# A change to a kernel

A Trainium2 kernel in raw Bass. Each change is traced through the code before it is run; then its result is given, and at the end why.

## The inputs

From the reference program:

~~~python
kernel_name = 'mk_decoder_preln_d1_seqx_r8_245d09'
~~~

The reference program's inputs, by name, type and shape:

~~~text
x: float32 [8, 256, 128]
ctx_1024: float32 [8, 512, 128]
mask_Bx1xSxS2_bf1: bool [8, 1, 256, 512]
L0_attn_Wq: float32 [128, 128]
L0_attn_Wk: float32 [128, 128]
L0_attn_Wv: float32 [128, 128]
L0_attn_Wo: float32 [128, 128]
L0_xattn_Wq: float32 [128, 128]
L0_xattn_bq: float32 [128]
L0_xattn_Wk: float32 [128, 128]
L0_xattn_bk: float32 [128]
L0_xattn_Wv: float32 [128, 128]
L0_xattn_bv: float32 [128]
L0_xattn_Wo: float32 [128, 128]
L0_xattn_bo: float32 [128]
L0_ffn_keys: float32 [16, 128]
L0_ffn_w1: float32 [16, 512, 128]
L0_ffn_b1: float32 [16, 512]
L0_ffn_w2: float32 [16, 128, 512]
L0_ffn_b2: float32 [16, 128]
L0_ffn_rw: float32 [16, 128]
L0_ffn_rb: float32 [16]
~~~

## The kernel

This version passes the check below. Parts that the changes do not touch are left out, as marked.

~~~python
from contextlib import ExitStack
import numpy as np
import concourse.bass as bass
from concourse import mybir
F32 = mybir.dt.float32
F32R = mybir.dt.float32r
BF16 = mybir.dt.bfloat16
U8 = mybir.dt.uint8
ALU = mybir.AluOpType
ACT = mybir.ActivationFunctionType
AX = mybir.AxisListType.X
P = 128
B, N, D = 8, 256, 128
M = 512
H, HD = 16, 8
TN, TM = N // P, M // P
NT = B * TN
R, G = 4, H // 4
GP = G // 2
E, TOPK, FF = 16, 4, 512
FC = FF // P
CAP = B * N
SLOTS = 256
TILES = (B * N * TOPK + E * (SLOTS - 1)) // SLOTS
RW = D + 2
EPS = 1e-5
BIG = float(2.0 ** 100)
# ... lines 28 to 31 left out
def wait(eng, sem, value, apart=None):
    if not isinstance(value, int) or value > 0:
        eng.wait_ge(sem, value)
        if apart is not None:
            eng.sem_inc(apart, 1)
# ... lines 37 to 57 left out
def decoder_block(nc, a, out):
    with ExitStack() as ctx:
        def sb(name, shape, dt=F32):
            return ctx.enter_context(nc.sbuf_tensor(name, shape, dt))
        def sem(name):
            return ctx.enter_context(nc.semaphore(name))
        X = sb("X", [P, NT, D])
        ident = sb("ident", [P, P])
        ident_bf = sb("ident_bf", [P, P], BF16)
        ident_r = sb("ident_r", [P, P], F32R)
        sel = sb("sel", [P, R * 9])
# ... lines 69 to 73 left out
        rec = sb("rec", [P, TN, H])
        On = sb("On", [P, TN, D])
        OnT = sb("OnT", [P, N])
        OT = sb("OT", [P, 2, N])
        HIq = sb("HIq", [P, NT, D], F32R)
        LOq = sb("LOq", [P, NT, D])
        rows = nc.dram_tensor("rows", ((E + 1) * CAP, RW), F32, kind="Internal").ap()
        picks = nc.dram_tensor("picks", (TOPK * CAP + TILES * SLOTS, D), F32, kind="Internal").ap()
        def arena(phase):
            top = ctx.enter_context(ExitStack())
            return top, lambda name, shape, dt=F32: top.enter_context(
                nc.sbuf_tensor(f"{phase}_{name}", [P] + list(shape), dt))
        def ps(name, shape):
            return ctx.enter_context(nc.psum_tensor(name, [P] + shape, F32))
        slot = [ps(f"slot{i}", [2, 512]) for i in range(2)]
        tps = [ps(f"tps{i}", [512]) for i in range(2)]
        ops = ps("ops", [2, N])
        bps = ps("bps", [512])
# ... lines 92 to 106 left out
        r_rdy, on_rdy, ont_rdy, s_done = sem("r_rdy"), sem("on_rdy"), sem("ont_rdy"), sem("s_done")
# ... lines 108 to 137 left out
        YR, ZR, FR, VW = 24, 16, 4, 9
# ... lines 139 to 141 left out
        at = [0]
# ... lines 143 to 159 left out
        UQ, UK = sS("UQ", [TN, H, 32], F32R), sS("UK", [TN, H, 32], F32R)
        GQ, GK = sS("GQ", [TN, H, 8], F32R), sS("GK", [TN, 4 * (H * 8 + 8)], F32R)
        UQT, UKT = sS("UQT", [2, G, N], F32R), sS("UKT", [2, G, N], F32R)
        GQT, GKT = sS("GQT", [2, N], F32R), sS("GKT", [2, 4, N], F32R)
# ... lines 164 to 167 left out
        S_ITEMS = ("UK01", "UK23", "GK01", "GK23", "UQ01", "UQ23", "GQ")
# ... lines 169 to 183 left out
        def over_base(n):
            b_at[0] += n
            return BASE[:, b_at[0] - n:b_at[0]]
        XNx = over_base(NT * D).rearrange("p (t d) -> p t d", t=NT)
        xnTx = over_base(NT * P)
# ... lines 189 to 195 stand in the diff
        keysT, rwT, rb_b = sB("keysT", [E]), sB("rwT", [E]), sB("rb", [E])
        kw, ksq, lc = sB("kw", [E]), sB("ksq", [E]), sB("lc", [E])
        ones, ones_bf, tri_bf = sB("ones", [P]), sB("ones_bf", [P], BF16), sB("tri_bf", [P], BF16)
# ... lines 199 to 204 left out
        ROW = sB("ROW", [2, TN, TOPK, RW])
        XT3 = sB("XT3", [TN * P])
        VE, R0, RT_, RSTD = (sB(n, [TN]) for n in ("VE", "R0", "RTMP", "RSTD"))
        LG = sB("LG", [TN, E])
# ... lines 209 to 212 left out
        IDX = sB("IDX", [2, TN, TOPK], U32)
# ... lines 214 to 217 left out
        AT_I = sB("AT_I", [TN, TOPK], I32)
        PAST, PASTN, MAPF, MAPI = sB("PAST", [E]), sB("PASTN", [E]), sB("MAPF", [4]), sB("MAPI", [2], I32)
        def sub_arena(phase):
            top = ctx.enter_context(ExitStack())
# ... lines 222 to 228 stand in the diff
        KFT = sX("KFT", [2, G, M], F32R)
        VX = sX("VX", [2, TM, H, VW])
        M8, MT8 = sX("M8", [2, TN, M], U8), sX("MT8", [2, TM, N], U8)
        MB, MBT = sX("MB", [2, TN, M], BF16), sX("MBT", [2, TM, N], BF16)
        MX = sX("MX", [TN, H])
        WR = 8
        W = sX("W", [WR, TM, N])
        OTX = sX("OT", [2, 2, N])
        VST = sX("VST", [TM, D])
# ... lines 238 to 241 left out
        c_in, m_in, mt_in = ([sem(f"{n}_in{i}") for i in range(2)] for n in ("c", "m", "mt"))
        t_full, t_act, t_dve = sem("t_full"), sem("t_act"), sem("t_dve")
        k_rdy, kf_rdy, qf_rdy, q2_rdy = sem("k_rdy"), sem("kf_rdy"), sem("qf_rdy"), sem("q2_rdy")
        qmax_rdy, rec_rdy = sem("qmax_rdy"), sem("rec_rdy")
        mb_rdy, mbt_rdy, vx_rdy = sem("mb_rdy"), sem("mbt_rdy"), sem("vx_rdy")
        mx_full = [sem(f"mx_full{i}") for i in range(2)]
        mx_rdy, e_full, e_rdy = sem("mx_rdy"), sem("e_full"), sem("e_rdy")
        pv_done, xo_rdy = sem("pv_done"), sem("xo_rdy")
# ... lines 250 to 263 left out
        rw_in, rt_const, kw_rdy = sem("rw_in"), sem("rt_const"), sem("kw_rdy")
# ... lines 265 to 270 left out
        sent = [sem(f"sent{i}") for i in range(2)]
# ... lines 272 to 277 left out
        z_in = [sem(f"z_in{i}") for i in range(TB)]
        z_sum, out_done = sem("z_sum"), sem("out_done")
        HS = H
# ... lines 281 to 298 stand in the diff
            return [((n, b + d), hs) for n, d, hs in T_LOOP if 0 <= b + d < B]
        T_ORDER = (list(T_FIRST) + list(T_NEXT) + [(x, "t") for b in range(B) for x, _ in t_loop(b)]
                   + [(x, "t") for x in T_TAIL])
        T_AT = {x: i for i, (x, _) in enumerate(T_ORDER)}
# ... lines 303 to 305 left out
        def t_emptied(*x):
            return t_count(T_AT[x])
        def t_bank(*x):
            return BANKS[T_ORDER[T_AT[x]][1]]
# ... lines 310 to 312 left out
        def normal_rows(eng, c):
            p = c % 2
            eng.wait_ge(rs_rdy, c + 1)
            wait(eng, sent[p], 16 * TN * TOPK * (c // 2))
# ... lines 317 to 324 left out
        def _(sp):
            x_t = a["x"].rearrange("b (t p) d -> p (b t) d", p=P)
            for q in range(4):
                sp.dma_start(X[:, 4 * q:4 * q + 4, :], x_t[:, 4 * q:4 * q + 4, :]).then_inc(x_in, 16)
            for j, n in enumerate(WEIGHTS[:3]):
                sp.dma_start(wqkv[:, j * D:(j + 1) * D], a[n]).then_inc(w_in, 16)
            sp.dma_start(wo_s[:, :], a["woT_s"]).then_inc(w_in, 16)
            sp.wait_ge(blank_rdy, 1)
            for e in range(E + 1):
                sp.dma_start(rows[e * CAP:(e + 1) * CAP, :].rearrange("(n p i) c -> p n (i c)", p=P, i=2),
                             blank[:, :, :].rearrange("p i c -> p (i c)").unsqueeze(1)
                             .broadcast_to([P, CAP // SLOTS, 2 * RW])).then_inc(fill_done, 16)
            sp.wait_ge(pv_full, R * G * (B - 1))
            sp.dma_start(wq_x[:, :], a["wqT_x"]).then_inc(wx_in, 16)
            sp.dma_start(wkv_x[:, 0:D], a["wkT_x"]).then_inc(wx_in, 16)
            sp.dma_start(wkv_x[:, D:2 * D], a["wvT_x"]).then_inc(wx_in, 16)
            sp.dma_start(wo_x[:, :], a["woT_x"]).then_inc(wx_in, 16)
# ... lines 342 to 352 stand in the diff
                sp.dma_start(dst, src).then_inc(rw_in, 16)
            w2_t = a["w2T"].rearrange("e (c p) d -> e p c d", p=P)
            def load_w2(e):
                sp.dma_start(W2[:, e * FC * D:(e + 1) * FC * D].rearrange("p (c d) -> p c d", c=FC), w2_t[e]
                             ).then_inc(w2_in, 16)
# ... lines 358 to 365 stand in the diff
                sp.dma_start(MT8[:, p], mT_t[c]).then_inc(mt_in[p], 16)
                if c == 1:
                    sp.wait_ge(q_prep, 1)
                if 1 <= c < 5:
                    for e in range(4 * c - 4, 4 * c):
                        sp.dma_start(W1[:, e * FF:(e + 1) * FF], a["w1T"][e]).then_inc(w1_in, 16)
                        if e < 12:
                            load_w2(e)
            sp.wait_ge(*t_emptied("proj", B - 1))
            for e in range(12, E):
                load_w2(e)
            sp.wait_ge(pv_done, R * G * B)
            sp.dma_start(B2B[:, :], a["b2"].rearrange("e d -> (e d)").partition_broadcast(P)).then_inc(b2_in, 16)
            sp.wait_ge(map_rdy, 1)
            for s in sent:
                sp.wait_ge(s, 16 * TN * TOPK * (B // 2))
            for t in range(TILES):
                s = t % NR
                wait(sp, rout[s], 32 * (t // NR))
                at = sp.value_load(MAPI[t:t + 1, 1:2], min_val=0, max_val=(E + 1) * CAP - SLOTS)
# ... lines 386 to 398 left out
        def _(g):
# ... lines 400 to 464 left out
            for p in range(2):
                ch.step(g.memset(VX[:, p, :, :, 8:9], 1.0))
            ch.sync()
# ... lines 468 to 473 stand in the diff
                cols, hs = slice(64 * half, 64 * half + 64), slice(8 * half, 8 * half + 8)
                for tt in range(TN):
                    for f, src in ((0, HQ), (8, HQ), (16, LOq)):
# ... lines 477 to 479 left out
            def k_features(c):
                if c:
                    g.wait_ge(t_full, T_AT["k3", c - 1] + 1)
                g.wait_ge(k_rdy, c * 2 + 2)
                g.tensor_copy(KF[:, :, :, 0:8], heads(KV[:, :, :])).then_inc(kf_rdy, 1)
                g.wait_ge(kf_rdy, c * 3 + 1)
                g.tensor_copy(KF[:, :, :, 16:24], KF[:, :, :, 0:8]).then_inc(kf_rdy, 1)
# ... lines 487 to 492 stand in the diff
            k_features(1)
            q_features(1, 0)
            ch.step(g.memset(ones[:, :], 1.0))
# ... lines 496 to 502 left out
            ch.step(g.iota(PAD[:], pattern=[[SLOTS, TILES], [1, 2]], base=TOPK * CAP, channel_multiplier=2))
            ch.link(g.iota(part_i[:, :], pattern=[[0, 1]], base=0, channel_multiplier=1))
            for dst, src in ((iota_f, iota_i), (step_f, step_i), (first_f, first_i), (part_f, part_i), (NEXT, first_i)):
                ch.step(g.tensor_copy(dst[:, :], src[:, :]))
# ... lines 507 to 513 stand in the diff
                g.wait_ge(at_rdy, c + 1)
                g.tensor_copy(ROW[:, p, :, :, D], AT_I[:]).then_inc(row_id, 1)
                g.wait_ge(row_id, c + 1)
                g.wait_ge(idx_rdy, c + 1)
# ... lines 518 to 540 stand in the diff
                g.wait_ge(y_rdy2, t + 1)
                for i in range(2):
                    g.indirect_dma_start(out=picks[:, :], out_offset=bass.IndirectOffsetOnAxis(
                        ap=GOAL[:, s, i:i + 1], axis=0), in_=ROUT[:, s, i, :], in_offset=None).then_inc(rout[s], 16)
        @block.scalar
        def _(act):
# ... lines 547 to 549 left out
            for t in range(0, NT, 2):
                act.wait_ge(qkv_full, t + 1)
                act.copy(QKV[:, t, :], tps[0][:, 0:3 * D]).then_inc(qkv_even, 1)
# ... lines 553 to 557 left out
            act.copy(HIq[:], QKV[:, :, 0:D]).then_inc(hi_rdy, 1)
            act.activation(HIk[:], QKV[:, :, D:2 * D], ACT.Copy, scale=-2.0).then_inc(hi_rdy, 1)
            act.copy(VF[:, :, :, 0:8], QKV[:, :, 2 * D:3 * D].rearrange("p t (h d) -> p t h d", d=HD)).then_inc(hi_rdy, 1)
            def item_copy(b, n):
# ... lines 562 to 567 left out
                src = tps[n % 2]
                if S_ITEMS[n] == "GQ":
                    act.copy(GQT[:, p], src[:, 0:N]).then_inc(s_tused, 1)
                else:
                    dst = {"UK": UKT, "GK": GKT, "UQ": UQT}[S_ITEMS[n][0:2]]
# ... lines 573 to 638 left out
                item_copy(b + 2, 3)
                out_copy(b, 0)
# ... lines 641 to 649 stand in the diff
                else:
                    half = 2 * int(n[1])
                    dst = QFT if n[0] == "q" else QFT2
                    ins = act.copy(dst[:, half:half + 2, :], src.rearrange("p (g n) -> p g n", g=2))
                ins.then_inc(t_act, 1)
            def weights_x(b, hs):
                u, j = hs // 2, hs % 2
                k = b * HS + hs
                act.wait_ge(e_full, 2 * (k + 1))
                wait(act, pv_done, R * (b * G + u // 2 - 1))
                at = 2 * u % WR
                act.activation(W[:, at:at + 2, 2 * j:2 * j + 2, :].rearrange("p h t n -> p h (t n)"),
# ... lines 662 to 670 stand in the diff
                act.wait_ge(lnv_rdy, c + 1)
                act.activation(R0[:, :], R0[:, :], ACT.Exp, scale=-0.5).then_inc(r0_rdy, 1)
            def pick_weights(c):
# ... lines 674 to 700 stand in the diff
            t_copy("n3", B - 1)
            pick_weights(B - 1)
            act.preload_act_table_set("gelu_and_others")
            def x_high(t):
                act.wait_ge(rows_full, t + 1)
                wait(act, h_full, 2 * (t - 1))
                act.copy(xTh[:, t % 2, :], tps[t % 2][:, 0:SLOTS]).then_inc(x_hi, 1)
            def stage_high(t):
                e = act.value_load(MAPI[t:t + 1, 0:1], min_val=0, max_val=E - 1)
                wait(act, h_full, 2 * (t - 1))
                act.copy(W1h[:, t % 2, :], W1[:, bass.ds(e * FF, FF)]).then_inc(w1_high, 1)
                return e
            def gelus(t, e):
                for c in range(FC):
                    if c == 0:
                        wait(act, y_full, t - 1)
# ... lines 717 to 723 left out
            at = stage_high(0)
            x_high(0)
            for t in range(TILES):
# ... lines 727 to 730 left out
                at = after
# ... lines 732 to 738 left out
        def _(pe):
# ... lines 740 to 750 left out
            def s_item(b, n):
# ... lines 752 to 756 left out
                dst = tps[n % 2]
# ... lines 758 to 762 left out
                else:
                    src = UK if what[1] == "K" else UQ
# ... lines 765 to 801 left out
            def turn(b, q):
# ... lines 803 to 830 left out
            for b in range(B + 2):
                product(b - 2, 2)
                product(b - 2, 3)
                for h in range(H):
# ... lines 835 to 848 left out
                    if h == 13:
                        turn(b - 1, 0)
# ... lines 851 to 865 stand in the diff
                    pe.wait_ge(kf_rdy, c * 3 + 3)
                    for t in range(TM):
                        ins = pe.transpose(dst.bitcast(F32R)[:, t * P:(t + 1) * P],
                                           KF[:, t, R * g:R * (g + 1), :].rearrange("p h f -> p (h f)"), ident_r[:, :])
                elif n in ("q0", "q1", "s0", "s1"):
                    half = int(n[1])
                    if n[0] == "q":
                        pe.wait_ge(qf_rdy, (c * 2 + half + 1) * 6)
                    else:
                        pe.wait_ge(q2_rdy, c * 2 + half + 1)
# ... lines 876 to 880 left out
                elif n == "ks":
                    pe.wait_ge(kw_rdy, 2)
                    pe.wait_ge(rt_const, 1)
                    ins = pe.matmul(dst[:, 0:E], ones[:, :], ksq[:, :], start=True, stop=True)
                elif n == "n3":
# ... lines 886 to 906 stand in the diff
                    if c:
                        pe.wait_ge(pick_rdy, c)
                        pe.matmul(bps[:, N:N + E], tri_bf[:, :], PK[:, 0, :], start=True, stop=True)
                        pe.matmul(bps[:, N + E:N + 2 * E], tri_bf[:, :], PK[:, 1, :], start=True, stop=False)
                        pe.matmul(bps[:, N + E:N + 2 * E], ones_bf[:, :], PK[:, 0, :], start=False, stop=True)
                        pe.matmul(bps[:, N + 2 * E:N + 3 * E], ones_bf[:, :], PK[:, 0, :], start=True, stop=False)
                        ins = pe.matmul(bps[:, N + 2 * E:N + 3 * E], ones_bf[:, :], PK[:, 1, :], start=False, stop=True)
                else:
                    for tt in range(TN):
# ... lines 916 to 921 stand in the diff
                if hs % 4 == 0:
                    pe.wait_ge(*t_emptied(f"k{hs // 4}", c))
                if hs % 8 == 0:
                    pe.wait_ge(*t_emptied(f"q{hs // 8}", c))
                for i in range(2):
                    h = h0 + i
                    g, r = h // R, slice(32 * (h % R), 32 * (h % R) + 24)
                    wait(pe, mx_rdy, 2 * n - 1 + i)
                    pe.matmul(tps[i][:, :], QFT[r, g, t * P:(t + 1) * P], KFT[r, c % 2, g, :],
                              start=True, stop=True).then_inc(mx_full[i], 1)
            def scores_x(b, hs):
                u, j = hs // 2, hs % 2
                k, g, p = b * HS + hs, u // 2, b % 2
                E = E_BANKS[k % 2]
                if hs == 0:
                    pe.wait_ge(mbt_rdy, b + 1)
                if hs % 8 == 0:
                    pe.wait_ge(*t_emptied(f"s{hs // 8}", b))
                wait(pe, e_rdy, k - 1)
# ... lines 941 to 943 left out
                for tt in range(2):
# ... lines 945 to 947 left out
                    for i in range(2):
                        r = 32 * ((2 * u + i) % R)
                        ins = pe.matmul(E[:, i, tt * N:(tt + 1) * N], KFT[r:r + 32, p, g, t * P:(t + 1) * P],
# ... lines 951 to 971 stand in the diff
            ln_tensor(pe, XNx, 1)
            pe.wait_ge(*t_emptied("kv1", 0))
            for q in range(4):
                pe.wait_ge(xt_rdy, 4 + q + 1)
                wait(pe, qx_used, q - 1)
# ... lines 977 to 987 left out
            for bank in ROUND[:4]:
                pe.wait_ge(*t_count(max(i for i, x in enumerate(T_NEXT) if x[1] == bank) + len(T_FIRST)))
            for b in range(B):
# ... lines 991 to 1006 stand in the diff
                s = t % NR
                pe.wait_ge(rin[s], 16 * (t // NR + 1))
                wait(pe, x_lo, t - 1)
# ... lines 1010 to 1012 left out
            def hidden(t):
                pe.wait_ge(x_lo, t + 1)
                pe.wait_ge(w1_low, t + 1)
                wait(pe, h_rdy, FC * (t - 1))
# ... lines 1017 to 1050 left out
        def _(dve):
# ... lines 1052 to 1056 left out
            Q, K = (QKV[:, :, j * D:(j + 1) * D] for j in range(2))
# ... lines 1058 to 1096 left out
            def back_at(b, k):
                if not 0 <= b < B:
                    return
                if k == 0:
                    dve.wait_ge(turn_full, 2 * b + 2)
                    o = bps[:, 0:2 * 144].rearrange("p (a n) -> p a n", n=9)
                    dve.reciprocal(rec[:].rearrange("p t h -> p (t h)"), o[:, :, 8]).then_inc(r_rdy, 1)
                    dve.wait_ge(r_rdy, b + 1)
                    dve.tensor_tensor(On[:].rearrange("p t (h d) -> p (t h) d", d=HD), o[:, :, 0:8],
                                      rec[:].rearrange("p t h -> p (t h)").unsqueeze(2).broadcast_to([P, TN * H, HD]),
                                      ALU.mult).then_inc(on_rdy, 1)
                elif k == 1:
                    dve.wait_ge(tr_full, b + 1)
                    dve.tensor_copy(OnT[:, :], bps[:, 0:N]).then_inc(ont_rdy, 1)
                else:
                    dve.wait_ge(pj_full, b + 1)
                    xb = X[:, bass.ts(b, TN), :]
                    dve.tensor_tensor(xb, bps[:, 0:N].rearrange("p (t d) -> p t d", t=TN), xb,
                                      ALU.add).then_inc(s_done, 1)
# ... lines 1116 to 1179 left out
            def keys_values(name, c):
                n = int(name[2])
                dve.wait_ge(t_full, T_AT[name, c] + 1)
                if n == 0:
                    wait(dve, kf_rdy, c * 3)
                    wait(dve, vx_rdy, c)
                src = t_bank(name, c).rearrange("p (t c) -> p t c", c=2 * D)
                dve.tensor_tensor(KV[:, 2 * n:2 * n + 2, :], src[:, :, 0:D],
                                  bkv_x[:, 0:D].unsqueeze(1).broadcast_to([P, 2, D]), ALU.add).then_inc(k_rdy, 1)
                dve.tensor_tensor(VST[:, 2 * n:2 * n + 2, :], src[:, :, D:2 * D],
                                  bkv_x[:, D:2 * D].unsqueeze(1).broadcast_to([P, 2, D]), ALU.add).then_inc(t_dve, 1)
# ... lines 1191 to 1201 stand in the diff
                if hs == 0:
                    dve.wait_ge(mb_rdy, c + 1)
                for i in range(2):
                    wait(dve, mx_rdy, 2 * n + i - 1)
# ... lines 1206 to 1209 left out
            def shift(c, half):
                hs = slice(8 * half, 8 * half + 8)
                dve.wait_ge(mx_rdy, c * (2 * H) + H * (half + 1))
                dve.wait_ge(t_full, T_AT[("q0", "q1")[half], c] + 1)
                dve.tensor_scalar(QF[:, :, hs, 24], MX[:, :, hs], -1.0, None,
                                  ALU.mult).then_inc(qmax_rdy, 1)
# ... lines 1216 to 1226 stand in the diff
                for t in range(TN * c, TN * c + TN):
                    rch.step(dve.bn_stats(bn_st[:, t, :], X[:, t, :]))
                rch.sync()
# ... lines 1230 to 1233 left out
            def refine(c):
                dve.wait_ge(r0_rdy, c + 1)
                wait(dve, row_rdy, TN * c)
                rch.link(dve.tensor_tensor(RT_[:, :], R0[:, :], R0[:, :], ALU.mult))
                rch.link(dve.tensor_tensor(RT_[:, :], RT_[:, :], VE[:, :], ALU.mult))
                rch.link(dve.tensor_scalar(RT_[:, :], RT_[:, :], -0.5, 1.5, ALU.mult, ALU.add))
                dve.tensor_tensor(RSTD[:, :], R0[:, :], RT_[:, :], ALU.mult).then_inc(rs_rdy, 1)
# ... lines 1241 to 1249 stand in the diff
                for tt in range(TN):
                    rch.step(dve.max_index(TOPI[:, tt, :], TOP[:, tt, :], LG[:, tt, :]))
# ... lines 1252 to 1257 stand in the diff
                                               TOPF[:, tt, 0:TOPK].unsqueeze(2).broadcast_to([P, TOPK, E]), ALU.is_equal))
                rch.sync()
                for tt in range(TN):
                    rch.step(dve.tensor_reduce(PKF[:, tt, :], EQ[:, tt].rearrange("p j e -> p e j"), AX, ALU.add))
                rch.sync()
                dve.tensor_copy(PK[:], PKF[:]).then_inc(pick_rdy, 1)
            def weigh(c):
                dve.wait_ge(x4_rdy, c + 1)
                rch.link(dve.tensor_reduce(SM[:, :], EX4[:, :, :], AX, ALU.add))
                rch.link(dve.reciprocal(RS[:, :], SM[:, :]))
                dve.tensor_tensor(ROW[:, c % 2, :, :, D + 1], EX4[:, :, :], RS[:, :].unsqueeze(2).broadcast_to([P, TN, TOPK]),
                                  ALU.mult).then_inc(wgt_rdy, 1)
            def place(c):
                rch.link(dve.tensor_tensor(POSB[:], bps[:, N:N + TN * E].rearrange("p (t e) -> p t e", e=E),
                                           NEXT[:, :].unsqueeze(1).broadcast_to([P, TN, E]), ALU.add))
                dve.tensor_tensor(NEXT[:, :], bps[:, N + TN * E:N + TN * E + E], NEXT[:, :], ALU.add).then_inc(t_dve, 1)
                for tt in range(TN):
                    rch.step(dve.tensor_tensor(POSQ[:, tt], EQ[:, tt], POSB[:, tt].unsqueeze(1).broadcast_to([P, TOPK, E]),
                                               ALU.mult))
                rch.sync()
                rch.link(dve.tensor_reduce(POSF[:, :, :].rearrange("p t j -> p (t j)"),
                                           POSQ[:].rearrange("p t j e -> p (t j) e"), AX, ALU.add))
                wait(dve, sent[c % 2], 16 * TN * TOPK * (c // 2))
                dve.tensor_copy(IDX[:, c % 2], POSF[:, :, :]).then_inc(idx_rdy, 1)
            def tile_map():
# ... lines 1283 to 1297 left out
                rch.link(dve.tensor_scalar(MAPF[:, 2:3], MAPF[:, 2:3], float(CAP // SLOTS - 1), float(SLOTS), ALU.min, ALU.mult))
                rch.link(dve.scalar_tensor_tensor(out=MAPF[:, 1:2], in0=MAPF[:, 3:4], scalar=float(CAP),
                                                  in1=MAPF[:, 2:3], op0=ALU.mult, op1=ALU.add))
# ... lines 1301 to 1321 stand in the diff
                    xb = X[:, bass.ts(b, TN), :]
                    dve.tensor_tensor(xb, bps[:, 0:N].rearrange("p (t d) -> p t d", t=TN), xb,
                                      ALU.add).then_inc(t_dve, 1)
# ... lines 1325 to 1329 left out
            for q in range(4):
                dve.wait_ge(qx_full, q + 1)
                dve.tensor_tensor(QX[:, 4 * q:4 * q + 4, :], tps[q % 2][:, :].rearrange("p (t d) -> p t d", d=D),
                                  bq_x[:, :].unsqueeze(1).broadcast_to([P, 4, D]), ALU.add).then_inc(qx_used, 1)
            dve.wait_ge(qx_used, 4)
            dve.wait_ge(xn_rdy, 2 * NT)
            ch.link(dve.tensor_copy(HIq[:], QX[:]))
            ch.step(dve.tensor_tensor(LOq[:], QX[:], HIq[:].bitcast(F32), ALU.subtract))
            ch.step(dve.tensor_tensor(X[:], X[:], bo_x[:, :].unsqueeze(1).broadcast_to([P, NT, D]), ALU.add))
# ... lines 1339 to 1345 stand in the diff
                if h == 7:
# ... lines 1347 to 1354 stand in the diff
                    dve.wait_ge(rw_in, 16 * 4)
                    dve.scalar_tensor_tensor(out=kw[:, :], in0=keysT[:, :], scalar=2.0, in1=rwT[:, :],
                                             op0=ALU.mult, op1=ALU.add).then_inc(kw_rdy, 1)
                    dve.tensor_tensor(ksq[:, :], keysT[:, :], keysT[:, :], ALU.mult).then_inc(kw_rdy, 1)
                if h == 15:
                    dve.wait_ge(t_full, T_AT["ks", 0] + 1)
                    dve.tensor_tensor(lc[:, :], rb_b[:, :], t_bank("ks", 0)[:, 0:E], ALU.subtract).then_inc(t_dve, 1)
            shift(0, 1)
            for b in range(B):
                here = t_loop(b)
# ... lines 1365 to 1397 stand in the diff
            def stage_low(t):
                e = dve.value_load(MAPI[t:t + 1, 0:1], min_val=0, max_val=E - 1)
                dve.wait_ge(w1_high, t + 1)
                dve.tensor_tensor(W1l[:, t % 2, :], W1[:, bass.ds(e * FF, FF)], W1h[:, t % 2, :].bitcast(F32),
                                  ALU.subtract).then_inc(w1_low, 1)
                return e
            def x_low(t):
                dve.wait_ge(x_hi, t + 1)
                dve.tensor_tensor(xTl[:, t % 2, :], tps[t % 2][:, 0:SLOTS], xTh[:, t % 2, :].bitcast(F32),
                                  ALU.subtract).then_inc(x_lo, 1)
            def weigh_out(t, e):
# ... lines 1409 to 1412 left out
                wait(dve, rout[s], 32 * (t // NR))
# ... lines 1414 to 1421 left out
            at = []
# ... lines 1423 to 1430 left out
            for q in range(TB):
                dve.wait_ge(z_in[q], 16 * TOPK)
                xq = X[:, 4 * q:4 * q + 4, :]
                for j in range(TOPK):
                    i = dve.tensor_tensor(xq, ZT[:, q, j], xq, ALU.add)
                    if j < TOPK - 1:
                        rch.link(i)
                i.then_inc(z_sum, 1)
# ... lines 1439 to 1445 stand in the diff
    for k in a:
        if "T_" in k or k.endswith("T"):
            a[k] = a[k].swapaxes(-1, -2)
# ... lines 1449 to 1463 left out
~~~

## The check

Each version is built for the chip and then run in the instruction-level simulator with its race detector on. The run must end, and the outputs must be finite and agree with the reference within bounds. A version can fail by a data race, a semaphore race, a deadlock, NaN or inf, wrong values, a read of memory that it has not written, or a refusal by the build. The simulator fills memory that was never written with NaN and refuses most reads of bytes that still belong to an earlier tile.

## Change 1, to the kernel above

~~~diff
--- before.py
+++ after.py
@@ -189,7 +189,7 @@
         QX = over_base(NT * D).rearrange("p (t d) -> p t d", t=NT)
         wq_x, wkv_x, wo_x = over_base(D), over_base(2 * D), over_base(D)
         bq_x, bkv_x, bo_x = over_base(D), over_base(2 * D), over_base(D)
-        CT = over_base(2 * TM * D).rearrange("p (k t d) -> p k t d", k=2, t=TM)
+        CT = over_base(2 * M).rearrange("p (k m) -> p k m", k=2)
         assert b_at[0] == E * FC * D
         W2 = BASE[:, :]
         W1 = sB("W1", [E * FF])
@@ -222,7 +222,6 @@
             return top, lambda name, shape, dt=F32: top.enter_context(
                 nc.sbuf_tensor(f"{phase}_{name}", [P] + list(shape), dt))
         topX, sX = sub_arena("X")
-        ctxT = sX("ctxT", [M])
         KV = sX("KV", [TM, D])
         QF, KF = sX("QF", [TN, H, 32], F32R), sX("KF", [TM, H, 32], F32R)
         QFT, QFT2 = sX("QFT", [G, N], F32R), sX("QFT2", [G, N], F32R)
@@ -281,18 +280,18 @@
         E_BANKS = (slot[0], slot[1])
         BANKS = {"t": bps[:, :], "m0": tps[0][:, :], "m1": tps[1][:, :], "e0": slot[0][:, 0, :],
                  "e1": slot[0][:, 1, :], "e2": slot[1][:, 0, :], "e3": slot[1][:, 1, :]}
-        T_FIRST = ((("ctx", 0), "m0"), (("kv0", 0), "m1"), (("kv1", 0), "m0"))
+        T_FIRST = ((("kv0", 0), "m1"), (("kv1", 0), "m0"))
         ROUND = ("e0", "e1", "e2", "e3", "t")
         T_NEXT = tuple((x, ROUND[i % 5]) for i, x in enumerate(
-            (("k0", 0), ("q0", 0), ("k1", 0), ("k2", 0), ("q1", 0), ("k3", 0), ("ctx", 1), ("kv0", 1), ("kv1", 1),
+            (("k0", 0), ("q0", 0), ("k1", 0), ("k2", 0), ("q1", 0), ("k3", 0), ("kv0", 1), ("kv1", 1),
              ("k0", 1), ("k1", 1), ("s0", 0), ("k2", 1), ("q0", 1), ("ks", 0))))
-        T_NEXT_AT = (-1, -1, -1, -1, -1, 0, 0, 1, 3, 6, 7, 9, 11, 13, 14)
-        T_LOOP = (("s1", 0, 0), ("k3", 1, 1), ("ctx", 2, 2), ("turn", -1, 3), ("kv0", 2, 4), ("q1", 1, 5),
-                  ("tr", -1, 6), ("kv1", 2, 7), ("proj", -1, 8), ("s0", 1, 10), ("k0", 2, 11), ("k1", 2, 12),
-                  ("q0", 2, 13), ("k2", 2, 14),
-                  ("n3", -1, 15))
-        T_TAIL = (("turn", B - 1), ("tr", B - 1), ("proj", B - 1), ("n3", B - 1), ("turn", B), ("tr", B))
-        ON_DVE = ("kv0", "kv1", "turn", "tr", "proj", "ks")
+        T_NEXT_AT = (-1, -1, -1, -1, -1, 0, 1, 3, 6, 7, 9, 11, 13, 14)
+        T_LOOP = (("s1", 0, 0), ("k3", 1, 1), ("n3", -2, 2), ("turn0", -1, 3), ("lg", -2, 4), ("q1", 1, 5),
+                  ("kv0", 2, 6), ("turn1", -1, 7), ("kv1", 2, 8), ("tr", -1, 9), ("s0", 1, 10), ("proj", -1, 11),
+                  ("k0", 2, 12), ("k1", 2, 13), ("q0", 2, 14), ("k2", 2, 15))
+        T_TAIL = (("turn0", B - 1), ("n3", B - 2), ("lg", B - 2), ("turn1", B - 1), ("tr", B - 1), ("proj", B - 1),
+                  ("n3", B - 1), ("lg", B - 1), ("tr", B))
+        ON_DVE = ("kv0", "kv1", "turn0", "turn1", "lg", "tr", "proj", "ks")
         def pair(hs):
             return 2 * (hs // 2 ^ 1), hs % 2
         def t_loop(b):
@@ -342,11 +341,10 @@
             for dst, n in ((bq_x[:, :], "bq_x"), (bkv_x[:, 0:D], "bk_x"), (bkv_x[:, D:2 * D], "bv_x"),
                            (bo_x[:, :], "bo_x")):
                 sp.dma_start(dst, a[n].partition_broadcast(P)).then_inc(wx_in, 16)
-            ctx_t = a["ctx"].rearrange("b (t p) d -> b p t d", p=P)
             m_t = a["mask"].rearrange("b (t p) m -> b p t m", p=P)
             mT_t = a["maskT"].rearrange("b (t p) q -> b p t q", p=P)
             for c in range(2):
-                sp.dma_start(CT[:, c], ctx_t[c]).then_inc(c_in[c], 16)
+                sp.dma_start(CT[:, c], a["ctxT"][c]).then_inc(c_in[c], 16)
             sp.wait_ge(s_done, B)
             for dst, src in ((keysT[:, :], a["keysT"]), (rwT[:, :], a["rwT"]), (rb_b[:, :], a["rb"].partition_broadcast(P)),
                              (B1[:], a["b1"])):
@@ -358,8 +356,8 @@
             for c in range(B):
                 p = c % 2
                 if c >= 2:
-                    sp.wait_ge(t_full, T_AT["ctx", c - 2] + 1)
-                    sp.dma_start(CT[:, p], ctx_t[c]).then_inc(c_in[p], 16)
+                    sp.wait_ge(t_full, T_AT["kv1", c - 2] + 1)
+                    sp.dma_start(CT[:, p], a["ctxT"][c]).then_inc(c_in[p], 16)
                 wait(sp, mb_rdy, c - 1)
                 sp.dma_start(M8[:, p], m_t[c]).then_inc(m_in[p], 16)
                 wait(sp, mbt_rdy, c - 1)
@@ -468,6 +466,10 @@
             g.sem_inc(x_const, 1)
             def heads(x):
                 return x.rearrange("p t (h d) -> p t h d", d=HD)
+            def values(c):
+                wait(g, pv_done, R * G * (c - 1))
+                g.wait_ge(*t_emptied("kv1", c))
+                g.tensor_copy(VX[:, c % 2, :, :, 0:8], heads(VST[:, :, :])).then_inc(vx_rdy, 1)
             def q_features(c, half):
                 if c:
                     g.wait_ge(t_full, T_AT[("s0", "s1")[half], c - 1] + 1)
@@ -487,6 +489,7 @@
                 g.tensor_tensor(KF[:, :, :, 8:16], heads(KV[:, :, :]), KF[:].bitcast(F32)[:, :, :, 0:8],
                                 ALU.subtract).then_inc(kf_rdy, 1)
             k_features(0)
+            values(0)
             g.wait_ge(q_prep, 1)
             q_features(0, 0)
             q_features(0, 1)
@@ -507,7 +510,7 @@
             ch.step(g.tensor_copy(PAD_F[:], PAD[:]))
             ch.sync()
             g.sem_inc(rt_const, 1)
-            def send(c):
+            def send_ready(c):
                 p = c % 2
                 wait(g, sent[p], 16 * TN * TOPK * (c // 2))
                 g.iota(AT_I[:], pattern=[[P, TN], [CAP, TOPK]], base=c * N, channel_multiplier=1).then_inc(at_rdy, 1)
@@ -518,23 +521,32 @@
                 g.wait_ge(wgt_rdy, c + 1)
                 if c == 0:
                     g.wait_ge(fill_done, 16 * (E + 1))
-                for tt in range(TN):
-                    for j in range(TOPK):
-                        g.indirect_dma_start(out=rows[:, :], out_offset=bass.IndirectOffsetOnAxis(
-                            ap=IDX[:, p, tt, j:j + 1], axis=0), in_=ROW[:, p, tt, j, :], in_offset=None
-                            ).then_inc(sent[p], 16)
+            def send(c, tt):
+                p = c % 2
+                for j in range(TOPK):
+                    g.indirect_dma_start(out=rows[:, :], out_offset=bass.IndirectOffsetOnAxis(
+                        ap=IDX[:, p, tt, j:j + 1], axis=0), in_=ROW[:, p, tt, j, :], in_offset=None
+                        ).then_inc(sent[p], 16)
             for b in range(B):
                 if b + 1 < B:
                     q_features(b + 1, 1)
+                if b >= 3:
+                    send(b - 3, 1)
+                if b + 1 < B:
+                    values(b + 1)
                 if b + 2 < B:
                     k_features(b + 2)
                     q_features(b + 2, 0)
+                if b >= 2:
+                    send_ready(b - 2)
+                    send(b - 2, 0)
                 if b:
                     normal_rows(g, b - 1)
-                if b >= 2:
-                    send(b - 2)
-            send(B - 2)
-            send(B - 1)
+            send(B - 3, 1)
+            for c in (B - 2, B - 1):
+                send_ready(c)
+                send(c, 0)
+                send(c, 1)
             for t in range(TILES):
                 s = t % NR
                 g.wait_ge(goal_rdy, t + 1)
@@ -641,9 +653,7 @@
             def t_copy(n, c):
                 src = t_bank(n, c)
                 act.wait_ge(t_full, T_AT[n, c] + 1)
-                if n == "ctx":
-                    ins = act.copy(ctxT[:, :], src)
-                elif n == "n3":
+                if n == "n3":
                     ins = act.copy(XT3[:, :], src[:, 0:TN * P])
                 elif n[0] == "k":
                     ins = act.copy(KFT[:, c % 2, int(n[1]), :], src)
@@ -662,9 +672,14 @@
                                E_BANKS[k % 2][:, :, :], ACT.Exp, scale=SCALE).then_inc(e_rdy, 1)
             def out_copy_x(b, q):
                 act.wait_ge(pv_done, R * (b * G + 2 * q + 2))
-                if b and q == 0:
-                    act.wait_ge(t_full, T_AT["turn", b - 1] + 1)
+                if b:
+                    act.wait_ge(t_full, T_AT[("turn0", "turn1")[q], b - 1] + 1)
                 act.copy(OTX[:, q, :, :], ops[:, :, :]).then_inc(xo_rdy, 1)
+            def mask_k(c):
+                act.wait_ge(mt_in[c % 2], 16 * (c // 2 + 1))
+                if c >= 2:
+                    act.wait_ge(e_full, 2 * HS * (c - 1))
+                act.activation(MBT[:, c % 2], MT8[:, c % 2], ACT.Copy, bias=-BIG, scale=BIG).then_inc(mbt_rdy, 1)
             def inverse_root(c):
                 act.wait_ge(ve_rdy, c + 1)
                 act.activation(R0[:, :], VE[:, :], ACT.Ln).then_inc(lnv_rdy, 1)
@@ -674,27 +689,31 @@
                 act.wait_ge(d4_rdy, c + 1)
                 act.activation(EX4[:, :, :], D4[:, :, :], ACT.Exp).then_inc(x4_rdy, 1)
             ln_scalar(act, 1)
-            t_copy("ctx", 0)
             ln_copy(act, xnTx, 1)
             for (n, c), _ in T_NEXT:
                 if n not in ON_DVE:
                     t_copy(n, c)
+                if n == "k3":
+                    mask_k(0)
             act.preload_act_table_set("natural_log_exp_and_others")
             for b in range(B):
                 here = t_loop(b)
                 for hs in range(HS):
                     weights_x(b, hs)
-                    if b and hs == 1:
+                    if b and hs == 3:
                         out_copy_x(b - 1, 1)
-                    if hs == 9:
+                    if hs == 11:
                         out_copy_x(b, 0)
-                    if b >= 2 and hs == 5:
+                    if b + 1 < B and hs == 2:
+                        mask_k(b + 1)
+                    if b >= 2 and hs == 6:
                         pick_weights(b - 2)
-                    if b and hs == 11:
+                    if b and hs == 13:
                         inverse_root(b - 1)
                     for (n, c), at in here:
                         if at == hs and n not in ON_DVE:
                             t_copy(n, c)
+            t_copy("n3", B - 2)
             out_copy_x(B - 1, 1)
             pick_weights(B - 2)
             inverse_root(B - 1)
@@ -851,15 +870,11 @@
             def item(n, c):
                 p, dst = c % 2, t_bank(n, c)
                 wait(pe, *t_before(n, c))
-                if n == "ctx":
+                if n in ("kv0", "kv1"):
                     pe.wait_ge(c_in[p], 16 * (c // 2 + 1))
-                    for t in range(TM):
-                        ins = pe.transpose(dst[:, t * P:(t + 1) * P], CT[:, p, t, :], ident[:, :])
-                elif n in ("kv0", "kv1"):
-                    pe.wait_ge(*t_emptied("ctx", c))
                     for j in range(2):
                         t = int(n[2]) * 2 + j
-                        ins = pe.matmul(dst[:, j * N:(j + 1) * N], ctxT[:, t * P:(t + 1) * P], wkv_x[:, :],
+                        ins = pe.matmul(dst[:, j * N:(j + 1) * N], CT[:, p, t * P:(t + 1) * P], wkv_x[:, :],
                                         start=True, stop=True)
                 elif n in ("k0", "k1", "k2", "k3"):
                     g = int(n[1])
@@ -886,21 +901,19 @@
                     pe.wait_ge(row_rdy, TN * (c + 1))
                     for tt in range(TN):
                         ins = pe.transpose(dst[:, tt * P:(tt + 1) * P], ROW[:, c % 2, tt, 0, 0:D], ident[:, :])
-                elif n == "turn":
-                    if c < B:
-                        pe.wait_ge(xo_rdy, (c + 1) * 2)
-                    for q in range(2) if c < B else ():
+                elif n in ("turn0", "turn1"):
+                    q = int(n[4])
+                    pe.wait_ge(xo_rdy, 2 * c + q + 1)
+                    for tt in range(TN):
                         for g in range(2):
-                            for tt in range(TN):
-                                at = tt * 144 + (2 * q + g) * 36
-                                ins = pe.matmul(bps[:, at:at + 36], OTX[:, q, g, tt * P:(tt + 1) * P], sel[:, :],
-                                                start=True, stop=True)
-                    if c:
-                        pe.wait_ge(*t_emptied("n3", c - 1))
-                        pe.wait_ge(kw_rdy, 2)
-                        for tt in range(TN):
-                            ins = pe.matmul(bps[:, 288 + tt * E:288 + (tt + 1) * E], XT3[:, tt * P:(tt + 1) * P], kw[:, :],
-                                            start=True, stop=True)
+                            ins = pe.transpose(dst[:, (2 * tt + g) * P:(2 * tt + g + 1) * P],
+                                               OTX[:, q, g, tt * P:(tt + 1) * P], ident[:, :])
+                elif n == "lg":
+                    pe.wait_ge(*t_emptied("n3", c))
+                    pe.wait_ge(kw_rdy, 2)
+                    for tt in range(TN):
+                        ins = pe.matmul(dst[:, tt * E:(tt + 1) * E], XT3[:, tt * P:(tt + 1) * P], kw[:, :],
+                                        start=True, stop=True)
                 elif n == "tr":
                     for tt in range(TN) if c < B else ():
                         ins = pe.transpose(bps[:, tt * P:(tt + 1) * P], On[:, tt, :], ident[:, :])
@@ -916,6 +929,7 @@
                         ins = pe.matmul(bps[:, tt * P:(tt + 1) * P], OnT[:, tt * P:(tt + 1) * P], wo_x[:, :],
                                         start=True, stop=True)
                 ins.then_inc(t_full, 1)
+            KEYS_AT = (((0,), (1,), (2,), (3,)), ((), (0, 1), (2,), (3,)))
             def maxima(c, hs):
                 h0, t = pair(hs)
                 n = c * HS + hs
@@ -951,21 +965,20 @@
                                         QFT2[r:r + 32, g, :], start=False, stop=(tt == 1))
                         if tt == 1:
                             ins.then_inc(e_full, 1)
-            def product_x(b, g, half):
+            def product_x(b, g, t):
                 k = b * G + g
-                pe.wait_ge(e_rdy, 4 * k + 3 + half)
-                if half == 0:
+                pe.wait_ge(e_rdy, 4 * k + 3 + t // 2)
+                if t == 0:
                     if g == 0:
                         pe.wait_ge(vx_rdy, b + 1)
                     if g % 2 == 0:
-                        wait(pe, xo_rdy, b * 2 + g // 2)
-                for t in (2 * half, 2 * half + 1):
-                    for r in range(R):
-                        h = R * g + r
-                        ins = pe.matmul(ops[32 * r:32 * r + VW, g % 2, :], VX[:, b % 2, t, h, :],
-                                        W[:, h % WR, t, :], start=(t == 0), stop=(t == TM - 1))
-                        if t == TM - 1:
-                            ins.then_inc(pv_done, 1)
+                        wait(pe, xo_rdy, k // 2)
+                for r in range(R):
+                    h = R * g + r
+                    ins = pe.matmul(ops[32 * r:32 * r + VW, g % 2, :], VX[:, b % 2, t, h, :],
+                                    W[:, h % WR, t, :], start=(t == 0), stop=(t == TM - 1))
+                    if t == TM - 1:
+                        ins.then_inc(pv_done, 1)
             pe.wait_ge(wx_in, 16 * 8)
             for (n, c), _ in T_FIRST:
                 item(n, c)
@@ -991,16 +1004,16 @@
                 here = t_loop(b)
                 for hs in range(HS):
                     scores_x(b, hs)
-                    if hs >= 4:
-                        if hs % 4 < 2:
-                            product_x(b, hs // 4 - 1, hs % 4)
-                    elif b and hs < 2:
-                        product_x(b - 1, G - 1, hs)
+                    for t in KEYS_AT[hs // 4 % 2][hs % 4]:
+                        if hs >= 4:
+                            product_x(b, hs // 4 - 1, t)
+                        elif b:
+                            product_x(b - 1, G - 1, t)
                     for (n, c), at in here:
                         if at == hs:
                             item(n, c)
-            for half in range(2):
-                product_x(B - 1, G - 1, half)
+            for t in range(TM):
+                product_x(B - 1, G - 1, t)
             for n, c in T_TAIL:
                 item(n, c)
             def rows_turn(t):
@@ -1191,11 +1204,6 @@
             def mask_q(c):
                 dve.wait_ge(m_in[c % 2], 16 * (c // 2 + 1))
                 dve.tensor_scalar(MB[:, c % 2], M8[:, c % 2], 1.0, BIG, ALU.subtract, ALU.mult).then_inc(mb_rdy, 1)
-            def mask_k(c):
-                dve.wait_ge(mt_in[c % 2], 16 * (c // 2 + 1))
-                if c >= 2:
-                    dve.wait_ge(e_full, 2 * HS * (c - 1))
-                dve.tensor_scalar(MBT[:, c % 2], MT8[:, c % 2], 1.0, BIG, ALU.subtract, ALU.mult).then_inc(mbt_rdy, 1)
             def maximum(c, hs):
                 h0, t = pair(hs)
                 n = c * HS + hs
@@ -1216,11 +1224,6 @@
                 dve.wait_ge(qmax_rdy, c * 2 + half + 1)
                 dve.scalar_tensor_tensor(out=QF[:, :, hs, 25], in0=MX[:, :, hs], scalar=-1.0, in1=QF[:].bitcast(F32)[:, :, hs, 24],
                                          op0=ALU.mult, op1=ALU.subtract).then_inc(q2_rdy, 1)
-            def values(c):
-                wait(dve, pv_done, R * G * (c - 1))
-                dve.wait_ge(*t_emptied("kv1", c))
-                dve.tensor_copy(VX[:, c % 2, :, :, 0:8],
-                                VST[:].rearrange("p t (h d) -> p t h d", d=HD)).then_inc(vx_rdy, 1)
             rch = Chain(dve, rt_step)
             def stats(c):
                 dve.wait_ge(*t_emptied("proj", c))
@@ -1241,9 +1244,10 @@
             def choose(c):
                 if c == 0:
                     dve.wait_ge(rt_const, 1)
-                dve.tensor_tensor(LG[:], bps[:, 288:288 + TN * E].rearrange("p (t e) -> p t e", e=E),
+                dve.wait_ge(t_full, T_AT["lg", c] + 1)
+                dve.tensor_tensor(LG[:], t_bank("lg", c)[:, 0:TN * E].rearrange("p (t e) -> p t e", e=E),
                                   lc[:, :].unsqueeze(1).broadcast_to([P, TN, E]), ALU.add).then_inc(t_dve, 1)
-                dve.wait_ge(*t_emptied("turn", c + 1))
+                dve.wait_ge(*t_emptied("lg", c))
                 for tt in range(TN):
                     rch.step(dve.max(TOP[:, tt, :], LG[:, tt, :]))
                 rch.sync()
@@ -1252,6 +1256,7 @@
                 dve.tensor_tensor(D4[:], TOP[:, :, 0:TOPK], TOP[:, :, 0:1].broadcast_to([P, TN, TOPK]),
                                   ALU.subtract).then_inc(d4_rdy, 1)
                 rch.sync()
+            def chosen(c):
                 rch.link(dve.tensor_copy(TOPF[:], TOPI[:]))
                 for tt in range(TN):
                     rch.step(dve.tensor_tensor(EQ[:, tt], iota_f[:, :].unsqueeze(1).broadcast_to([P, TOPK, E]),
@@ -1301,21 +1306,19 @@
                 dve.tensor_copy(MAPI[:, :], MAPF[:, 0:2]).then_inc(map_rdy, 1)
             def back_at(n, b):
                 dve.wait_ge(t_full, T_AT[n, b] + 1)
-                if n == "turn" and b == B:
-                    choose(b - 1)
-                elif n == "tr" and b == B:
-                    place(b - 1)
-                elif n == "turn":
-                    o = bps[:, 0:2 * 144].rearrange("p (a n) -> p a n", n=9)
-                    dve.reciprocal(rec[:].rearrange("p t h -> p (t h)"), o[:, :, 8]).then_inc(rec_rdy, 1)
-                    dve.wait_ge(rec_rdy, b + 1)
-                    dve.tensor_tensor(On[:].rearrange("p t (h d) -> p (t h) d", d=HD), o[:, :, 0:8],
-                                      rec[:].rearrange("p t h -> p (t h)").unsqueeze(2).broadcast_to([P, TN * H, HD]),
-                                      ALU.mult).then_inc(t_dve if b == 0 else on_rdy, 1)
-                    if b:
-                        choose(b - 1)
+                if n in ("turn0", "turn1"):
+                    q = int(n[4])
+                    o = t_bank(n, b).rearrange("p (t h x) -> p t h x", t=TN, x=32)
+                    rq = rec[:, :, 8 * q:8 * q + 8]
+                    dve.reciprocal(rq, o[:, :, :, 8]).then_inc(rec_rdy, 1)
+                    dve.wait_ge(rec_rdy, 2 * b + q + 1)
+                    dve.tensor_tensor(On[:, :, 64 * q:64 * q + 64].rearrange("p t (h d) -> p t h d", d=HD), o[:, :, :, 0:8],
+                                      rq.unsqueeze(3).broadcast_to([P, TN, H // 2, HD]), ALU.mult).then_inc(t_dve, 1)
                 elif n == "tr":
-                    dve.tensor_copy(OnT[:, :], bps[:, 0:N]).then_inc(t_dve if b == 0 else ont_rdy, 1)
+                    if b < B:
+                        i = dve.tensor_copy(OnT[:, :], bps[:, 0:N])
+                        if b == 0:
+                            i.then_inc(t_dve, 1)
                     if b:
                         place(b - 1)
                 else:
@@ -1339,7 +1342,6 @@
             ch.sync()
             dve.sem_inc(q_prep, 1)
             dve.wait_ge(x_const, 1)
-            values(0)
             mask_q(0)
             for h in range(H):
                 maximum(0, h)
@@ -1347,8 +1349,6 @@
                     shift(0, 0)
                 if h in (2, 4):
                     keys_values(("kv0", "kv1")[h // 4], 1)
-                if h == 10:
-                    mask_k(0)
                 if h == 12:
                     mask_q(1)
                 if h == 13:
@@ -1365,33 +1365,37 @@
                 for hs in range(HS):
                     if b + 1 < B:
                         maximum(b + 1, hs)
-                        if hs == 2:
-                            values(b + 1)
-                        if hs == 3:
-                            mask_k(b + 1)
                         if hs in (7, 15):
                             shift(b + 1, hs // 8)
-                    if b + 2 < B and hs == 12:
+                    if b + 2 < B and hs == 13:
                         mask_q(b + 2)
                     for (n, c), at in here:
                         if at == hs and n in ("kv0", "kv1"):
                             keys_values(n, c)
-                        elif at == hs and n in ("turn", "tr", "proj"):
+                        elif at == hs and n in ("turn0", "turn1", "tr", "proj"):
                             back_at(n, c)
-                    if b and hs == 9:
+                        elif at == hs and n == "lg":
+                            choose(c)
+                    if b >= 2 and hs == 5:
+                        chosen(b - 2)
+                    if b >= 2 and hs == 10:
+                        weigh(b - 2)
+                    if b and hs == 12:
                         stats(b - 1)
-                    if b and hs == 12:
+                    if b and hs == 14:
                         refine(b - 1)
-                    if b >= 2 and hs == 7:
-                        weigh(b - 2)
-            back_at("turn", B - 1)
+            back_at("turn0", B - 1)
+            choose(B - 2)
+            chosen(B - 2)
+            back_at("turn1", B - 1)
             weigh(B - 2)
             back_at("tr", B - 1)
             back_at("proj", B - 1)
             stats(B - 1)
             refine(B - 1)
             normal_rows(dve, B - 1)
-            back_at("turn", B)
+            choose(B - 1)
+            chosen(B - 1)
             weigh(B - 1)
             back_at("tr", B)
             tile_map()
@@ -1439,7 +1443,7 @@
 _IN = {"x": "x", "wqT_s": "L0_attn_Wq", "wkT_s": "L0_attn_Wk", "wvT_s": "L0_attn_Wv", "woT_s": "L0_attn_Wo",
        "wqT_x": "L0_xattn_Wq", "wkT_x": "L0_xattn_Wk", "wvT_x": "L0_xattn_Wv", "woT_x": "L0_xattn_Wo",
        "bq_x": "L0_xattn_bq", "bk_x": "L0_xattn_bk", "bv_x": "L0_xattn_bv", "bo_x": "L0_xattn_bo",
-       "ctx": "ctx_1024", "keysT": "L0_ffn_keys", "rwT": "L0_ffn_rw", "rb": "L0_ffn_rb",
+       "ctxT": "ctx_1024", "keysT": "L0_ffn_keys", "rwT": "L0_ffn_rw", "rb": "L0_ffn_rb",
        "w1T": "L0_ffn_w1", "b1": "L0_ffn_b1", "w2T": "L0_ffn_w2", "b2": "L0_ffn_b2"}
 def lay_out(inputs):
     a = {k: np.asarray(inputs[v]) for k, v in _IN.items()}
~~~

### Trace

1. The hunks in order.
 - CT becomes `[2, M]` per partition: 1024 floats, as 2·4·128 before. `ctxT` (SBUF) goes.
 - T_FIRST, T_NEXT, T_NEXT_AT, T_LOOP and T_TAIL: `ctx` goes, `turn` splits into `turn0`/`turn1`, `lg` is new, n3 moves to offset -2.
 - sp loads `a["ctxT"][c]`; the reload waits on `kv1` of c-2.
 - g: `values` moves here from dve; `send` splits into `send_ready` and `send(c, tt)`.
 - act: `out_copy_x` waits change; `mask_k` moves here from dve.
 - pe: kv reads CT; turn is full transposes; `lg` is its own item; `product_x` goes per t.
 - dve: `choose` splits off `chosen`; `back_at`, the loop and the tail are reordered.
 - `_IN`: key `ctxT`.

2. Input layout. `lay_out` swaps axes for keys with `k.endswith("T")`, so ctxT becomes [B, D, M]. `a["ctxT"][c]` is [128, 512] and `CT[:, c]` is [128, 512]. The matmul `CT[:, p, t*P:(t+1)*P]` by wkv_x (256 columns) puts D on the contraction. Shapes agree.

3. List lengths. T_NEXT: k0,q0,k1,k2,q1,k3,kv0,kv1,k0,k1,s0,k2,q0,ks = 14. T_NEXT_AT has 14: -1 five times, then 0,1,3,6,7,9,11,13,14. Banks by i%5: k0 e0, q0 e1, k1 e2, k2 e3, q1 t, k3 e0, kv0(1) e1, kv1(1) e2, k0(1) e3, k1(1) t, s0 e0, k2(1) e1, q0(1) e2, ks e3. Does the printed preparation order hold? dve runs `keys_values` at h=2 and 4, and ks at h=15; act copies the others in order. The pe emission at h by T_NEXT_AT lies in left-out lines.

4. `ROUND[:4]` wait: for each bank the last index in T_NEXT plus `len(T_FIRST)` (now 2). The order index follows the new length. It is t_count of that item, consistent.

5. Loop items per b: s1(b), k3(b+1), n3(b-2), turn0(b-1), lg(b-2), q1(b+1), kv0(b+2), turn1(b-1), kv1(b+2), tr(b-1), s0(b+1), proj(b-1), k0,k1,q0,k2(b+2). All use bank `t`, one after another, each waiting through `t_before`. The tail: turn0(7), n3(6), lg(6), turn1(7), tr(7), proj(7), n3(7), lg(7), tr(8). Is every n3/lg 0..7 covered? The loop gives b-2 = 0..5 and the tail 6, 7. Yes.

6. Emptying counts: t_count is left out, but counts act and dve items by ON_DVE apparently. dve must increment t_dve once per ON_DVE item in T_ORDER order. kv: one increment on VST. turn0, turn1: one each. lg: one in choose. proj: one. tr(0): one on OnT. tr(b in 1..7): one in place, on the NEXT add, after the OnT copy. tr(8): one. For tr with b≥1 the OnT copy has no semaphore; does pe's proj then read OnT under an ordering? proj waits for t_emptied("tr") through bank `t`, and t_dve comes from the later NEXT instruction on dve. ont_rdy carried no wait in the printed cross path before, and the same dve queue is in-order; the Trainium skill states VectorE as strict FIFO, so completion of the later add follows the copy. POSB via `rch.link` stands between.

7. turn0's write of On: is On read for tr after both halves? tr follows turn1 in bank order and waits on its emptying, so both On halves are in. Does turn0(b) overwrite On while tr(b-1) reads it? turn0 waits t_full of itself, and pe issues it after tr; transposes complete in program order per the skill's statement on MATMULs. Closed.

8. turn layout: block `2*tt+g` of 128 columns holds OTX[:, q, g, tt] transposed, with columns 32r + x. View `(t h x)`, x=32: t stride 256, h = 4g+r. Head 8q+h is right, column 8 is the denominator since VX column 8 is 1. dst totals 512 floats, one bank. Does OTX hold NaN in rows 32r+9..31? `act.copy(OTX[:, q], ops)` reads all 128 partitions of ops as before; previously `sel` multiplied every row, so ops had finite contents there. A transpose by identity also reads all rows, so the same finiteness serves.

9. out_copy_x(b,q), b≥1, waits t_full of turn q of b-1: turn1(b-1) is issued in iteration b at hs=7, turn0(b-1) at hs=3. out_copy_x(b,0) runs at hs=11 and out_copy_x(b,1) at hs=3 of b+1, so both are past. turn0(b-1) at hs=3 needs xo_rdy 2(b-1)+1, from hs 11 of b-1. turn1(b-1) at hs=7 needs xo 2b, from act hs=3 of b. That copy needs pv_done R*(bG) from product_x(b-1,3), which pe issues by KEYS_AT at hs//4=0: t 0..3 at hs 0..3. It precedes pe hs=7.

10. product_x timing. k groups: at hs 4..7, row 1 of KEYS_AT: (), (0,1), (2,), (3,). product(b,0) waits e_rdy 4k+3+t//2. W has 8 slots with `at = 2*u % 8`; e_rdy per hs; group g covers hs 4g..4g+3, j interleaves t halves (`2*j:2*j+2`). For t 0,1: hs 4g (j=0,u) and 4g+2 (j=0,u+1), so 4k+3 is right; t 2,3 need 4k+4. At hs=8, row 0, product(b,1,0) runs after scores 8; e_rdy 4k+3 is hs=6's exp, past. Group 2 (g=2, hs 12, row 1): `xo_rdy` wait k//2 = 2b+1 for g=2; that is out_copy_x(b,0), act hs=11. At pe hs=13 the wait needs act hs 11, whose pv_done R*(4b+2) comes from product(b,1,3) at pe hs=11. act hs 11 weights needs scores 11: issued. scores at 12,13 wait e_rdy k-1, i.e. exps 10, 11: act does weights 11 before the copy. No cycle. For g=0 at hs=5: k//2 = 2b, from act hs=3 of b. Fine. Act's weights wait pv_done `R*(b*G+u//2-1)`: at u=4 (hs 8) needs G groups b·4+1, i.e. product g=0 at hs 5..7. Scores 8 runs on pe before those weights. Closed; at hs 12 needs group 1, done at pe hs 11.

11. act loop stalls: hs=2 mask_k(b+1) waits mt_in and, for c≥2, e_full 2·16·(c-1) = 32b, i.e. all scores of b-1. Past. mask value: MT8·BIG − BIG gives 0 or −BIG; 2^100 is exact in bf16. activation with `ACT.Copy` and an immediate bias is legal as used with scale elsewhere; a U8 input is converted. Is a float bias refused for Copy? The skill says scale and bias may be immediates, so it holds.
 mask_k(0) placed at `n == "k3"`: only k3(0) occurs in T_NEXT, so once. sp loads MT8[c] after mbt_rdy c-1; act produces in order 0..7. sp's `c==1` wait on q_prep comes after MT8. sp reloads CT[c=2] on t_full of kv1(0); reload c=3 on kv1(1). Then c=4 needs kv1(2), issued in b=0 at pe hs=8; M8/MT8 for 2, 3 precede it.

12. mask_q(b+2) on dve at hs=13 overwrites MB[c%2], b%2, as read by maximum(b) in an earlier trip. Later than before, safe; M8 in before: maximum(b+1) waits mb_rdy b+2.  mask_q(1) at h=12 covers the next. Does sp's M8 load for c wait mb_rdy c-1 and MT8 mbt_rdy c-1; M8[c=3] waits mb_rdy 2, satisfied early.

13. values(c) on g. It waits pv_done 16(c-1), and t_emptied kv1 c, then vx_rdy. In loop b: values(b+1) needs pv_done 16b, i.e. product_x(b-1,3) at pe hs 3 of b. Pe needs vx_rdy b+1 at hs=5 for batch b: values(b) runs in g iteration b-1 after q_features(b,1), which needs t_full s1(b-1) and presumably mx for half 1 only by feature counts, and `send(b-4,1)`. Before values, q_features(b+1,1) in g iteration b waits t_full s1(b) at hs=0. Fine. VST WAR: keys_values kv0(c) waits vx_rdy c before VST writes: kv0(b+2) at dve hs=6 needs vx_rdy b+2, i.e. values(b+1), needing pv_done 16b from pe hs 3. Available, subject to g progress: g before it does send(b-3,1).
 VX memset and first values: `ch.sync()` stands between.

14. g progress: k_features(b+2) waits t_full k3(b+1) (hs 1) and k_rdy (kv1(b+2), hs 8). q_features(b+2,0) waits s0(b+1), hs 10. send_ready(b-2) waits row_id, idx_rdy b-1 (place(b-2), at tr(b-1), hs 9), wgt_rdy (hs 10). normal_rows(b-1) waits rs_rdy b (refine hs 14) and sent[p] for c//2 : c=b-1 needs 16·8·((b-1)//2), which counts sends of batch b-3 complete, including send(b-3,1) issued at the top of iteration b. Fine. Then n3(b-2) at pe hs=2 of b needs row_rdy 2(b-1), from normal_rows(b-2) in g iteration b-1. Fine.
 ROW parity: normal_rows(b-1) writes ROW[(b-1)%2] once batch b-3 is sent; ROW[b%2] holds b-2, whose send tt=1 remains. AT_I: iota for the batch waits `sent[p]`, which covers other-parity? AT_I is only read by the g copy to ROW, finished by row_id. Fine.
 IDX: place(c) waits sent[c%2] 128·(c//2): for c=b-1 at... place index is b_arg-1: tr(b-1) in loop b runs place(b-2), parity b; batch b-4 must be sent: send(b-4,1) was issued at the top of g iteration b-1. Fine.
 weigh(b-2) at dve hs 10 writes ROW column D+1, after place's wait. Fine.

15. dve tr(b-1) calls place(b-2): pe's tr item for c≥1 waits pick_rdy c and computes counts. c=b-1 needs pick_rdy b-1, i.e. chosen(b-2) at dve hs=5, before tr at 9. In the tail chosen(6) precedes tr(7), chosen(7) precedes tr(8). At pe, tr with c=0 has only transposes; dve `if b: place`. Good. PK/EQ: chosen(c) overwrites EQ after place(c-1) in-order, with rch.sync. PK read by pe tr(c) done before t_full, which dve saw.

16. choose(c) in loop at lg hs=4: LG read by max after `t_emptied("lg", c)`, t_dve own count. D4/EX4: act pick_weights(b-2) at hs=6 waits d4_rdy b-1. D4 rewritten after weigh(c-1) saw x4_rdy. In the tail: choose(7) after weigh(6). In act's tail: `t_copy("n3", 6)`, out_copy_x(7,1), pick(6), inverse_root(7). turn0(7) is first on pe, n3(6) waits its emptying, dve back_at turn0(7) first. lg(6), choose(6), chosen(6), turn1(7) needs xo_rdy 16 from out_copy_x(7,1) on act, after n3 copy(6). Good. XT3: t_copy n3(7) overwrites after lg(6)? n3(7) is in bank `t` after lg(6) on pe, whose t_full act waits. Good. kw/lc: lc from ks(0) before the loop on dve. rt_const waited at c==0.

17. stats(b-1) at hs=12 waits t_emptied proj(b-1), dve hs 11; refine at hs 14 waits r0_rdy from act hs 13. On act, inverse_root(b-1) at hs=13 waits ve_rdy from dve at hs 12. dve hs 12 includes maximum(b+1,12), needing pe. pe's maxima are in order. lnv_rdy links Ln to Exp. dve at refine waits act at 13; act hs 13 needs scores_x(b,13); pe hs 13 items k1(b+2) at 13 wait bank `t` from k0 copy on act hs 12. No cycle. kv0(b+2) at hs 6 on dve waits kf_rdy 3(b+2), from k_features(b+1) in the previous g iteration. turn1 at 7 fits; lg at 4 needs n3 copy on act hs 2, past. act hs=3 out_copy waits product(b-1,3,3), pe hs 3, issued after scores 3 and before turn0 at 3. pe's turn0 waits bank after n3(act hs 2). Fine.

18. MX: shift(b+1,0) at hs 7 waits t_full q0(b+1), issued earlier at b-1 hs 14. q1(b+1) at hs 5 before shift at 15. q_features waits are in place. pe k0(b+2) at hs 12 waits kf_rdy 3(b+3), from k_features(b+2), needing kv1 at dve hs 8 — enabled. k0 copy overwrites KFT[c%2=b%2, 0] while scores_x(b, 13..15) still read: group index is u//2, so g=0 is read at hs 0..3 only; k1 at 13 follows hs 4..7, k2 at 15 (g=2, hs 8..11), k3 at the next b's hs 1. pe order puts those scores first. q0(b+2) writes QFT groups 0,1 at hs 14: maxima(b+1) of half 0 use hs 0..7. s0(b+1) at hs 10 overwrites QFT2 half 0, read by scores hs 0..7. Good.

19. Does `sem` `on_rdy`/`ont_rdy` self-attention use change? Only fewer increments. rec: turn reciprocal with rec_rdy 2b+q+1 counts right. The new g copy VST→VX reads SBUF only; transposes in fp32 are as elsewhere. ACT Exp/Ln/Copy stay within the table set.

20. Forecast: nothing found fails on printed lines. The riskiest new access is the VX write on g against pe's reads, closed by `wait(g, pv_done, R * G * (c - 1))` and vx_rdy; next, the unsignalled OnT copy, closed by the later t_dve add on an in-order queue. What remains uncertain is the left-out t_before/t_count and the race detector's view of those. The version is expected to pass.

Verdict before the run: it passes the check (chance of passing: 71 in 100).

### Result

The version passed the check. It also gave the right result on a Trainium2 chip.

## Why change 1 passed

A near version failed with a data race:

~~~text
PsumBankConflict: PSUM bank conflict (core 0): Activation READ(ops) and the earlier PE WRITE(ops) both use PSUM bank 6, partitions 0-31, and nothing orders them: the earlier instruction is PE instruction #1324 and engine Activation is only synchronized with PE instructions through #1323.
Prior Instruction I-7491 :  PE Matmult wait:S[e_rdy]>=7 out=[dt.float32@ops_set+256:[[512, 9], [1, 256]]] in=[dt.float32@X_W_set+4096:[[8192, 128], [1, 256]], dt.float32@X_VX_set+36:[[1152, 128], [1, 9]]] start_tensor_calc=True stop_tensor_calc=False tile_size=(128, 32) tile_position=(0, 0) 
[cut]
~~~

From that version to this one (the hunks that bear on the fault; 5 others are left out):

~~~diff
--- before.py
+++ after.py
@@ -671,9 +671,9 @@
                 act.activation(W[:, at:at + 2, 2 * j:2 * j + 2, :].rearrange("p h t n -> p h (t n)"),
                                E_BANKS[k % 2][:, :, :], ACT.Exp, scale=SCALE).then_inc(e_rdy, 1)
-            def out_copy_x(b, g):
-                act.wait_ge(pv_done, R * (b * G + g + 1))
+            def out_copy_x(b, q):
+                act.wait_ge(pv_done, R * (b * G + 2 * q + 2))
                 if b:
-                    act.wait_ge(t_full, T_AT[("turn0", "turn1")[g // 2], b - 1] + 1)
-                act.copy(OTX[:, g // 2, g % 2, :], ops[:, g % 2, :]).then_inc(xo_rdy, 1)
+                    act.wait_ge(t_full, T_AT[("turn0", "turn1")[q], b - 1] + 1)
+                act.copy(OTX[:, q, :, :], ops[:, :, :]).then_inc(xo_rdy, 1)
             def mask_k(c):
                 act.wait_ge(mt_in[c % 2], 16 * (c // 2 + 1))
@@ -972,5 +972,6 @@
                     if g == 0:
                         pe.wait_ge(vx_rdy, b + 1)
-                    wait(pe, xo_rdy, k - 1)
+                    if g % 2 == 0:
+                        wait(pe, xo_rdy, k // 2)
                 for r in range(R):
                     h = R * g + r
~~~

The easiest place to break is `act.copy(OTX[:, q, :, :], ops[:, :, :])`. `ops` is `[2, N]` in fp32, 2 x 256 x 4 = 2048 bytes, so both halves lie in one PSUM bank. The PSUM page's rule is that a TensorE write and a ScalarE read may not meet in one bank and quadrant, even at disjoint columns.

The near version copied one half at a time. `out_copy_x(0, 0)` waited for `pv_done` of 4, the end of group 0. Group 1 did not wait for that copy: the value in `wait(pe, xo_rdy, k - 1)` is zero for k = 1. The message names that pair. PE #1324 waits `e_rdy` >= 7 (4 * 1 + 3), writes `ops_set+256` and reads `X_VX_set+36`, head 4. Activation is synchronized only through #1323.

Here the copy waits `R * (b * G + 2 * q + 2)`, so both groups of the pair have finished. The next pair's even group waits `wait(pe, xo_rdy, k // 2)`; its odd group follows on the same queue. No PE write to `ops` is left beside the read. This version also ran right on a chip; no chip run of the near version is given, though the PSUM page says such a pair raises `PSUM_COLLISION`.

The trace in hindsight. Steps 9 and 10 decided it: they matched the copy's `pv_done` target of R*(4b+2) and the `xo_rdy` wait of 2b+1 for g = 2, and found no cycle. They treated this as ordering and deadlock; no step notes that the two halves of `ops` share a bank, the reason the waits must span the pair. Step 20 ranks the VX write as riskiest instead. Step 6 rests on an inference from strict FIFO to completion for `OnT`, and on `Chain`, which is left out; steps 6 and 20 also lean on the unprinted `t_count` and `t_before`. The result leaves no failure from these in the simulator or in the chip run given.

To carry over. When a copy out of PSUM or its waits are regrouped, add up the tile's bytes per bank: if two halves share a 2 KiB bank and quadrant, the reader on another engine must be ordered against the writers of both: it waits for the writers before it, and the next writer, of either half, waits for the reader.
